# Causal attention block followed by a routed mixture of experts

A Trainium2 kernel in raw Bass, and a series of changes to it. Each change is traced through the code, then its result is given.

The kernel takes four batches of 512 tokens through `attention_block` and then `experts_block`. In attention the tensor engine writes units into a three-slot PSUM `ring`, the scalar and vector engines copy them out, and within a batch `take` holds a unit back until the readers of the unit three places earlier have raised `act_units` and `dve_units`. `values` multiplies masked `probs` with `V` into the two halves of `att_ps`, and `copy_att` empties them. In the experts block Pool splits 28 weight tiles into `w_hi` and `w_lo`, each with two halves of seven tiles, while turns of 14 steps compute the gate, up and down products and add `y_ps` into `ysum`. Semaphore counts that grow over the whole run order the engines.

## The inputs

The reference program's inputs, by name, type and shape:

~~~text
L0_attn_x: float32 [4, 512, 256]
L0_attn_Wq: float32 [256, 256]
L0_attn_Wk: float32 [256, 256]
L0_attn_Wv: float32 [256, 256]
L0_attn_Wo: float32 [256, 256]
L0_ffn_gate_w: float32 [16, 256]
L0_ffn_expert_gate_up: float32 [16, 352, 256]
L0_ffn_expert_down: float32 [16, 256, 176]
L0_ffn_shared_gate_up: float32 [1408, 256]
L0_ffn_shared_down: float32 [256, 704]
L0_ffn_shared_gate_vec: float32 [1, 256]
~~~

## The kernel

This version passes the check below. Parts that the changes do not touch are left out, as marked.

~~~python
from contextlib import ExitStack
import concourse.bass as bass
from concourse import mybir
P = 128
B, S, D = 4, 512, 256
H, DH = 16, 16
TB = S // P
NT = B * TB
KT = D // P
E, K, I, SI = 16, 4, 176, 704
EPS = 1e-5
SLOTS = 6
SR = SLOTS * DH
MR = 3
QR = SR + MR
OCT = 8
QUAD = 4
FT = -(-(E * I + SI) // P)
CH = 7
NCH = FT // CH
GC = E + 1
NEG = -1e30
ALU = mybir.AluOpType
ACT = mybir.ActivationFunctionType
AX = mybir.AxisListType
# ... lines 26 to 28 left out
Q_HI, Q_MID, Q_LOW = slice(0, 3), slice(3, 6, 2), 4
K_HI, K_MID, K_LOW = slice(2, 5), slice(0, 6, 5), 1
SLOT_HI, SLOT_MID = 2, 5
ORDER = [("turn", 0), ("turn", 1), ("qkv", 0), ("turn", 2), ("qkv", 1), ("split", 0), ("stack", 0),
# ... lines 33 to 36 left out
TAIL = ["wo", "turn2", "router", "lturn", "cturn"]
MAXU = [(0, 0, 8, 4), (1, 0, 4, 2), (1, 4, 4, 2)] + [(i, h, 2, 1) for i in (2, 3) for h in range(0, OCT, 2)]
SCU = [(0, 0, 2), (0, 2, 2), (1, 0, 2), (1, 2, 2), (2, 0, 4), (3, 0, 4)]
SC_LAST = [1, 3, 4, 5]
USERS = {"turn": ["AD"], "qkv": ["AD"], "stack": ["A", "D"], "max": ["D"] * len(MAXU), "mturn": ["A"],
         "attend": ["A"] * len(SCU), "wo": ["D", "D"], "turn2": ["AD"], "router": ["A"], "lturn": ["D"],
         "cturn": ["A"], "split": [], "norm": ["D"], "turn1": ["AD"]}
RING = 3
def plan_units():
    first, act, dve = {}, [], []
    a = d = 0
    for stage in ORDER + [(name, 0) for name in TAIL]:
        first[stage] = len(act)
        for who in USERS[stage[0]]:
            a += "A" in who
            d += "D" in who
            act.append(a)
            dve.append(d)
    users = [who for stage in ORDER + [(name, 0) for name in TAIL] for who in USERS[stage[0]]]
    return first, act, dve, users
FIRST, ACT_UPTO, DVE_UPTO, UNIT_USERS = plan_units()
UNITS = len(UNIT_USERS)
ACT_UNITS, DVE_UNITS = ACT_UPTO[-1], DVE_UPTO[-1]
assert UNITS % RING == 0
def apart(eng):
    eng.nop(nofuse=True)
class Steps:
    def __init__(self, engine, sem, per_turn, turn):
        self.engine, self.sem, self.per_turn, self.turn, self.n = engine, sem, per_turn, turn, 0
    def add(self, ins):
        self.n += 1
        ins.then_inc(self.sem, 1)
    def wait(self):
        self.engine.wait_ge(self.sem, self.turn * self.per_turn + self.n)
DVE_STEPS = 52
def attention_block(nc, t, x_in, wqkv_in, wo_in, gw_in, rope_in):
    with ExitStack() as ctx:
        def sb(name, shape, dt=F32):
            return ctx.enter_context(nc.sbuf_tensor(name, shape, dt))
        def sem(name):
            return ctx.enter_context(nc.semaphore(name))
        ring = ctx.enter_context(nc.psum_tensor("ring", [P, RING, 2, 512], F32))
        ring16 = ring[:].rearrange("p r b n -> p r (b n)").bitcast(BF16)
        att_ps = ctx.enter_context(nc.psum_tensor("att_ps", [P, 2, 512], F32))
# ... lines 81 to 92 left out
        QT = sb("QT", [P, H, S], BF16)
        KTt = sb("KTt", [P, H, S], BF16)
        V = sb("V", [P, TB, H, 2 * DH])
# ... lines 96 to 163 left out
        def unit(stage, n=0):
            return (FIRST[stage] + n) % RING
        def wait_unit(eng, b, stage, n=0):
            eng.wait_ge(unit_ready, b * UNITS + FIRST[stage] + n + 1)
        def head_pairs(ap):
            return ap.rearrange("p (h i e) -> p h i e", i=DH // 2, e=2)
        @block.sync
        def _(sp):
            sp.dma_start(t["x"][:, 0:TB, :], x_in[:, 0:TB, :]).then_inc(x_in_sem, 16)
            sp.dma_start(ws_qkv, wqkv_in).then_inc(wstage_in, 16)
            sp.dma_start(rope[:], rope_in).then_inc(const_in, 16)
            sp.dma_start(ws_wo, wo_in).then_inc(wstage_in, 16)
            sp.dma_start(ws_gw, gw_in).then_inc(wstage_in, 16)
            for c in range(1, B):
                sp.wait_ge(x_in_sem, c * 16)
                sp.dma_start(t["x"][:, c * TB:(c + 1) * TB, :],
                             x_in[:, c * TB:(c + 1) * TB, :]).then_inc(x_in_sem, 16)
            with sp.Fori(0, B) as b:
                for g in range(2):
                    sp.wait_ge(act_units, b * ACT_UNITS + ACT_UPTO[FIRST[("mturn", g)]])
                    for part in range(MR):
                        sp.dma_start(QT[SR + part:SR + part + 1, g * OCT:(g + 1) * OCT, :],
                                     nT[part * OCT:(part + 1) * OCT, g, :]).then_inc(nrows_in[g], 16)
        @block.gpsimd
        def _(pool):
            pool.memset(ident[:], 1.0).then_inc(pool_const, 1)
            pool.memset(causal[:], 0.0).then_inc(pool_const, 1)
            pool.memset(lower[:], 1.0).then_inc(pool_const, 1)
            pool.memset(V[:, :, :, DH:2 * DH], 1.0).then_inc(ones_set, 1)
            pool.memset(cparts[:], 0.0).then_inc(ones_set, 1)
            pool.wait_ge(ones_set, 2)
            pool.memset(KTt[SR:P, :, :], 1.0).then_inc(ones_set, 1)
            pool.wait_ge(ones_set, 3)
            pool.wait_ge(pool_const, 3)
            pool.affine_select(out=ident[:], in_=ident[:], pattern=[[1, P]], compare_op=ALU.is_equal, fill=0.0,
                               base=0, channel_multiplier=-1).then_inc(pool_const, 1)
            pool.affine_select(out=causal[:], in_=causal[:], pattern=[[-1, P]], compare_op=ALU.is_ge, fill=NEG,
                               base=0, channel_multiplier=1).then_inc(pool_const, 1)
            pool.affine_select(out=lower[:], in_=lower[:], pattern=[[1, E], [-1, E]], compare_op=ALU.is_gt, fill=0.0,
                               base=0, channel_multiplier=0).then_inc(pool_const, 1)
            pool.wait_ge(pool_const, 6)
            pool.tensor_copy(ident16[:], ident[:]).then_inc(pool_const, 1)
            with pool.Fori(0, B) as b:
                for kind, n in ORDER:
                    if kind == "qkv":
                        pool.wait_ge(dve_units, b * DVE_UNITS + DVE_UPTO[FIRST[(kind, n)]])
                        pool.tensor_tensor(rot[:, n % 2, :], cosd[:, n % 2, :], sind[:, n % 2, :],
                                           ALU.add).then_inc(roped, 1)
                    elif kind == "split":
                        pool.wait_ge(q_mid_ready, 2 * (b * TB + n + 1))
                        r = rest[:, n % 2, :].rearrange("p (h d) -> p h d", d=DH)
                        sk = stack[:, n % 2].rearrange("p h (s d) -> p h s d", d=DH)
                        pool.tensor_tensor(sk[:, 0:H, Q_LOW, :], r[:, 0:H, :], sk[:, 0:H, SLOT_MID, :],
                                           ALU.subtract).then_inc(stack_ready, 1)
                        pool.tensor_tensor(sk[:, H:2 * H, K_LOW, :], r[:, H:2 * H, :], sk[:, H:2 * H, SLOT_MID, :],
                                           ALU.subtract).then_inc(stack_ready, 1)
                    elif kind == "attend":
                        for u, (j, h0, nh) in enumerate(SCU):
                            pool.wait_ge(act_units, b * ACT_UNITS + ACT_UPTO[FIRST[(kind, n)] + u])
                            apart(pool)
                            w = S - j * P
                            slot = (n * len(SCU) + u) % 4
                            stride = 512 if j == 0 else w
                            p = probs[:, slot, 0:nh * stride].rearrange("p (h n) -> p h n", h=nh)[:, :, 0:P]
                            pool.affine_select(out=p, in_=p, pattern=[[0, nh], [1, P]], compare_op=ALU.is_ge,
                                               fill=0.0, base=0, channel_multiplier=-1).then_inc(masked, 1)
        @block.scalar
        def _(act):
            act.wait_ge(wstage_in, 48)
            nc.scalar.copy(wqkv_hi[:], ws_qkv).then_inc(w_hi, 1)
            nc.scalar.copy(wo_hi[:], ws_wo).then_inc(w_hi, 1)
            nc.scalar.copy(gw_hi[:], ws_gw).then_inc(w_hi, 1)
            act.wait_ge(w_lo, 3)
            act.wait_ge(ones_set, 3)
            def norm_root(b, k):
                act.wait_ge(norm_var, b * 3 + k + 1)
                nc.scalar.activation(nw[:], ve[:], ACT.Ln).then_inc(norm_ln, 1)
                act.wait_ge(norm_ln, b * 3 + k + 1)
                nc.scalar.activation(rs[:], nw[:], ACT.Exp, scale=-0.5).then_inc(norm_y, 1)
            def copy_att(b, n):
                act.wait_ge(pv_done, (b * QUAD + n + 1) * TB)
                if n >= 2:
                    wait_unit(act, b, ("norm", n - 2))
                nc.scalar.copy(att[:, n % 2, :], att_ps[:, n % 2, :]).then_inc(att_copied, 1)
            with act.Fori(0, B) as b:
                norm_root(b, 0)
                for kind, n in ORDER:
                    st = (kind, n)
                    if kind == "turn":
                        wait_unit(act, b, st)
                        nc.scalar.copy(xT_hi[:, n % 2], ring[:, unit(st), 0, 0:KT * P].rearrange(
                            "p (k n) -> p k n", k=KT)).then_inc(act_units, 1)
                    elif kind == "qkv":
                        wait_unit(act, b, st)
                        nc.scalar.copy(V[:, n, :, 0:DH], ring[:, unit(st), 1, 0:D].rearrange(
                            "p (h d) -> p h d", d=DH)).then_inc(act_units, 1)
                        act.wait_ge(roped, b * TB + n + 1)
                        if n >= 2:
# ... lines 262 to 264 left out
                        for a, where in ((0, Q_HI), (H, K_HI)):
                            src = r[:, a:a + H, :].unsqueeze(2).to_broadcast([P, H, 3, DH])
                            nc.scalar.copy(sk[:, a:a + H, where, :], src).then_inc(q_hi_ready, 1)
                    elif kind == "stack":
                        wait_unit(act, b, st)
                        nc.scalar.copy(QT[0:SR, :, n * P:(n + 1) * P], ring16[0:SR, unit(st), :].rearrange(
                            "p (h n) -> p h n", h=H)).then_inc(act_units, 1)
                    elif kind == "mturn":
                        wait_unit(act, b, st)
                        nc.scalar.copy(nT[:, n, :], ring16[0:MR * OCT, unit(st), 0:S]).then_inc(act_units, 1)
                    elif kind == "attend":
                        for u, (j, h0, nh) in enumerate(SCU):
                            wait_unit(act, b, st, u)
                            w = S - j * P
                            m = n * len(SCU) + u
                            old = m - 4
                            if old >= 0:
                                act.wait_ge(pv_done, b * QUAD * TB + (old // len(SCU)) * TB
                                            + SCU[old % len(SCU)][0] + 1)
                            src = ring[:, unit(st, u)]
                            if j == 1:
                                src = src[:, :, 0:w]
                                dst = probs[:, m % 4, 0:nh * w].rearrange("p (h n) -> p h n", h=nh)
                            else:
                                src = src.rearrange("p b n -> p (b n)")[:, 0:nh * w]
                                dst = probs[:, m % 4, 0:nh * w]
                            nc.scalar.activation(dst, src, ACT.Exp, scale=float(DH) ** -0.5).then_inc(act_units, 1)
                            if u == 2 and n > 0:
                                copy_att(b, n - 1)
                    elif kind == "norm" and n == QUAD - 1:
                        copy_att(b, n)
                    elif kind == "turn1":
                        wait_unit(act, b, st)
                        nc.scalar.copy(attT_hi[:], ring[:, unit(st)]).then_inc(act_units, 1)
                norm_root(b, 1)
                norm_root(b, 2)
                st = ("turn2", 0)
                wait_unit(act, b, st)
                nc.scalar.copy(t["x2T_hi"][:, :, bass.ds(b * S, S)], ring[:, unit(st)]).then_inc(act_units, 1)
                st = ("router", 0)
                wait_unit(act, b, st)
                nc.scalar.copy(logT[:], ring[:, unit(st), 0, :]).then_inc(act_units, 1)
                act.wait_ge(lcent, b + 1)
                nc.scalar.activation(eprob[:, :, 0:E], eprob[:, :, 0:E], ACT.Exp).then_inc(exp_ready, 1)
                nc.scalar.activation(eprob[:, :, E:GC], logit[:, :, E:GC], ACT.Exp, scale=-1.0).then_inc(exp_ready, 1)
                st = ("cturn", 0)
                wait_unit(act, b, st)
                nc.scalar.copy(t["combT"][:, bass.ds(b * S, S)], ring16[:, unit(st), 0:S]).then_inc(act_units, 1)
        @block.vector
        def _(dve):
            dve.wait_ge(w_hi, 3)
            nc.vector.tensor_tensor(wqkv_lo[:], ws_qkv, wqkv_hi[:].bitcast(F32), ALU.subtract).then_inc(w_lo, 1)
            nc.vector.tensor_tensor(wo_lo[:], ws_wo, wo_hi[:].bitcast(F32), ALU.subtract).then_inc(w_lo, 1)
            nc.vector.tensor_tensor(gw_lo[:], ws_gw, gw_hi[:].bitcast(F32), ALU.subtract).then_inc(w_lo, 1)
            dve.wait_ge(const_in, 16)
            dve.wait_ge(pool_const, 7)
            dve.wait_ge(ones_set, 3)
            x_all = t["x"]
            with dve.Fori(0, B) as b:
                step = Steps(dve, dve_step, DVE_STEPS, b)
                def norm_scale(k, sources):
                    apart(dve)
                    for s in range(TB):
                        ins = nc.vector.bn_stats(stats[:, s, :], sources[s])
                    step.add(ins)
                    step.wait()
                    apart(dve)
                    for s in range(TB):
                        ins = nc.vector.bn_aggr(mv[:, s, :], stats[:, s, :])
                    step.add(ins)
                    step.wait()
                    nc.vector.tensor_scalar(ve[:], mv[:, :, 1], EPS, None, ALU.add).then_inc(norm_var, 1)
                    dve.wait_ge(norm_y, b * 3 + k + 1)
                    step.add(nc.vector.tensor_tensor(nw[:], rs[:], rs[:], ALU.mult))
                    step.wait()
                    step.add(nc.vector.tensor_tensor(nw[:], nw[:], ve[:], ALU.mult))
                    step.wait()
                    step.add(nc.vector.tensor_scalar(nw[:], nw[:], -0.5, 1.5, ALU.mult, ALU.add))
                    step.wait()
                    step.add(nc.vector.tensor_tensor(rs[:], rs[:], nw[:], ALU.mult))
                    step.wait()
                dve.wait_ge(x_in_sem, (b + 1) * 16)
                norm_scale(0, [x_all[:, bass.ds(b * TB + s, 1), :].rearrange("p o n -> p (o n)") for s in range(TB)])
                for s in range(TB):
                    nc.vector.tensor_scalar(xn[:, s, :],
                                            x_all[:, bass.ds(b * TB + s, 1), :].rearrange("p o n -> p (o n)"),
                                            mv[:, s, 0:1], rs[:, s:s + 1], ALU.subtract,
                                            ALU.mult).then_inc(xn_ready, 1)
                for kind, n in ORDER:
                    st = (kind, n)
                    if kind == "turn":
                        dve.wait_ge(act_units, b * ACT_UNITS + ACT_UPTO[FIRST[st]])
                        nc.vector.tensor_tensor(xT_lo[:, n % 2], ring[:, unit(st), 0, 0:KT * P].rearrange(
                            "p (k n) -> p k n", k=KT), xT_hi[:, n % 2].bitcast(F32), ALU.subtract
                        ).then_inc(dve_units, 1)
                    elif kind == "qkv":
                        wait_unit(dve, b, st)
# ... lines 362 to 372 left out
                        for e in range(2):
                            ins = nc.vector.tensor_tensor(sd[:, :, :, e], qk[:, :, :, 1 - e],
                                                          sin[:, :, :, e].to_broadcast(wide), ALU.mult)
                        ins.then_inc(dve_units, 1)
                    elif kind == "split":
                        dve.wait_ge(q_hi_ready, 2 * (b * TB + n + 1))
# ... lines 379 to 386 left out
                    elif kind == "stack":
                        wait_unit(dve, b, st, 1)
                        nc.vector.tensor_copy(KTt[0:SR, :, n * P:(n + 1) * P], ring16[0:SR, unit(st, 1), :].rearrange(
                            "p (h n) -> p h n", h=H)).then_inc(dve_units, 1)
                    elif kind == "max":
                        for u, (i, h0, nh, hb) in enumerate(MAXU):
# ... lines 393 to 396 left out
                            nc.vector.tensor_reduce(nmax[:, i, h:h + nh].rearrange("p (b h) -> p b h", h=hb), src,
                                                    AX.X, ALU.max, negate=True).then_inc(dve_units, 1)
                        o = slice(n * OCT, (n + 1) * OCT)
                        dve.wait_ge(dve_units, b * DVE_UNITS + DVE_UPTO[FIRST[st] + len(MAXU) - 1])
                        step.add(nc.vector.tensor_copy(nparts[:, :, n, 0, :], nmax[:, :, o]))
                        step.wait()
# ... lines 403 to 409 left out
                    elif kind == "norm":
# ... lines 411 to 414 left out
                        nc.vector.tensor_tensor(
                            attn[:, :, n * QUAD * DH:(n + 1) * QUAD * DH].rearrange("p s (a d) -> p s a d", a=QUAD),
                            o[:, :, :, 0:DH], rsum[:, n % 2].unsqueeze(3).to_broadcast([P, TB, QUAD, DH]),
                            ALU.mult).then_inc(dve_units, 1)
                    elif kind == "turn1":
                        dve.wait_ge(act_units, b * ACT_UNITS + ACT_UPTO[FIRST[st]])
                        nc.vector.tensor_tensor(attT_lo[:], ring[:, unit(st)], attT_hi[:].bitcast(F32),
                                                ALU.subtract).then_inc(dve_units, 1)
                st = ("wo", 0)
                wait_unit(dve, b, st, 1)
# ... lines 425 to 428 left out
                for s in range(TB):
# ... lines 430 to 433 left out
                    if s % 2:
                        ins.then_inc(dve_units, 1)
                dve.wait_ge(dve_units, b * DVE_UNITS + DVE_UPTO[FIRST[st] + 1])
                step.wait()
                for s in range(TB):
# ... lines 439 to 443 left out
                for s in range(TB):
                    nc.vector.tensor_scalar(xn[:, s, :],
                                            x_all[:, bass.ds(b * TB + s, 1), :].rearrange("p o n -> p (o n)"),
                                            mv[:, s, 0:1], rs[:, s:s + 1], ALU.subtract,
                                            ALU.mult).then_inc(xn2_ready, 1)
                st = ("turn2", 0)
                dve.wait_ge(act_units, b * ACT_UNITS + ACT_UPTO[FIRST[st]])
                nc.vector.tensor_tensor(t["x2T_lo"][:, :, bass.ds(b * S, S)], ring[:, unit(st)],
                                        t["x2T_hi"][:, :, bass.ds(b * S, S)].bitcast(F32),
                                        ALU.subtract).then_inc(dve_units, 1)
                st = ("lturn", 0)
                wait_unit(dve, b, st)
                nc.vector.tensor_copy(logit[:], ring[:, unit(st), 0, :].rearrange(
                    "p (s n) -> p s n", s=TB)[:, :, 0:GC]).then_inc(dve_units, 1)
                dve.wait_ge(dve_units, b * DVE_UNITS + DVE_UPTO[FIRST[st]])
                wide = [P, TB, E]
                step.add(nc.vector.tensor_reduce(small[:, 1, :], logit[:, :, 0:E], AX.X, ALU.max))
# ... lines 461 to 510 left out
        def _(pe):
            pe.wait_ge(pool_const, 7)
            pe.wait_ge(ones_set, 3)
            pe.wait_ge(w_lo, 3)
            def values(b, n, j):
                pe.wait_ge(masked, b * QUAD * len(SCU) + n * len(SCU) + SC_LAST[j] + 1)
                if j == 0 and n >= 2:
                    pe.wait_ge(att_copied, b * QUAD + n - 1)
                w = S - j * P
                for a in range(QUAD):
                    u = next(u for u, (jj, h0, nh) in enumerate(SCU) if jj == j and h0 <= a < h0 + nh)
                    slot = (n * len(SCU) + u) % 4
                    o = (a - SCU[u][1]) * w
                    ins = nc.tensor.matmul(att_ps[32 * a:32 * a + 32, n % 2, j * P:S], V[:, j, n * QUAD + a, :],
                                           probs[:, slot, o:o + w], start=(j == 0), stop=(j == TB - 1))
                ins.then_inc(pv_done, 1)
            with pe.Fori(0, B) as b:
                def take(stage, n=0):
                    u = FIRST[stage] + n
                    v = u - RING
                    if v >= 0:
                        who, a, d = UNIT_USERS[v], ACT_UPTO[v], DVE_UPTO[v]
                        if "A" in who:
                            pe.wait_ge(act_units, b * ACT_UNITS + a)
                        if "D" in who:
                            pe.wait_ge(dve_units, b * DVE_UNITS + d)
                    return u % RING
                def products(out, left, right, first, last):
                    for i, (l, r) in enumerate(((0, 0), (0, 1), (1, 0))):
                        ins = nc.tensor.matmul(out, left[l], right[r], start=first and i == 0, stop=last and i == 2)
                    return ins
                for kind, n in ORDER:
                    st = (kind, n)
# ... lines 544 to 550 left out
                    elif kind == "qkv":
                        pe.wait_ge(act_units, b * ACT_UNITS + ACT_UPTO[FIRST[("turn", n)]])
                        pe.wait_ge(dve_units, b * DVE_UNITS + DVE_UPTO[FIRST[("turn", n)]])
                        r = take(st)
                        for bank, cols in ((0, slice(0, 2 * D)), (1, slice(2 * D, 3 * D))):
# ... lines 556 to 568 left out
                    elif kind == "max":
                        if n == 0:
                            pe.wait_ge(act_units, b * ACT_UNITS + ACT_UPTO[FIRST[("stack", TB - 1)] + 1])
                            pe.wait_ge(dve_units, b * DVE_UNITS + DVE_UPTO[FIRST[("stack", TB - 1)] + 1])
                        for u, (i, h0, nh, hb) in enumerate(MAXU):
                            r = take(st, u)
# ... lines 575 to 590 left out
                    elif kind == "attend":
                        pe.wait_ge(nrows_in[n * QUAD // OCT], (b + 1) * 16 * MR)
                        todo = list(enumerate(SC_LAST))
                        for u, (j, h0, nh) in enumerate(SCU):
# ... lines 595 to 606 left out
                    elif kind == "norm":
                        pe.wait_ge(att_copied, b * QUAD + n + 1)
                        r = take(st)
                        for s in range(TB):
# ... lines 611 to 613 left out
                    elif kind == "turn1":
                        pe.wait_ge(dve_units, b * DVE_UNITS + DVE_UPTO[FIRST[("norm", QUAD - 1)]])
                        r = take(st)
                        for s in range(TB):
# ... lines 618 to 621 left out
                st = ("wo", 0)
                pe.wait_ge(act_units, b * ACT_UNITS + ACT_UPTO[FIRST[("turn1", 0)]])
                pe.wait_ge(dve_units, b * DVE_UNITS + DVE_UPTO[FIRST[("turn1", 0)]])
                for s in range(TB):
                    if s % 2 == 0:
# ... lines 627 to 642 left out
                st = ("router", 0)
                pe.wait_ge(act_units, b * ACT_UNITS + ACT_UPTO[FIRST[("turn2", 0)]])
                pe.wait_ge(dve_units, b * DVE_UNITS + DVE_UPTO[FIRST[("turn2", 0)]])
                r = take(st)
                for k in range(KT):
# ... lines 648 to 651 left out
                st = ("lturn", 0)
                pe.wait_ge(act_units, b * ACT_UNITS + ACT_UPTO[FIRST[("router", 0)]])
                r = take(st)
                for s in range(TB):
                    ins = nc.tensor.transpose(ring[:, r, 0, s * P:(s + 1) * P], logT[:, s * P:(s + 1) * P], ident[:])
                ins.then_inc(unit_ready, 1)
                st = ("cturn", 0)
                pe.wait_ge(cparts_ready, b + 1)
                r = take(st)
                for s in range(TB):
                    ins = nc.tensor.transpose(ring16[:, r, s * P:(s + 1) * P], cparts[:, s, :], ident16[:])
                ins.then_inc(unit_ready, 1)
                pe.wait_ge(act_units, (b + 1) * ACT_UNITS)
                pe.wait_ge(dve_units, (b + 1) * DVE_UNITS)
def experts_block(nc, t, w_in, sel_in, out):
    with ExitStack() as ctx:
        def sb(name, shape, dt=F32):
            return ctx.enter_context(nc.sbuf_tensor(name, shape, dt))
        def sem(name):
            return ctx.enter_context(nc.semaphore(name))
        def pb(name, shape):
            return ctx.enter_context(nc.psum_tensor(name, shape, F32))
        GU = 2 * KT * P
# ... lines 675 to 677 left out
        y_ps = pb("y_ps", [P, TB, D])
        w_stage = sb("w_stage", [P, 2, GU + D])
        w_hi = sb("w_hi_sb", [P, 2, CH, GU + D], F32R)
        w_lo = sb("w_lo_sb", [P, 2, CH, GU + D], F32R)
        select = sb("select", [P, FT, P], BF16)
        silu = sb("silu", [P, 2, S])
        weighted = sb("weighted", [P, 2, S])
        hid = sb("hid", [P, 2, S])
        hid_hi = sb("hid_hi", [P, 2, S], F32R)
        hid_lo = sb("hid_lo", [P, 2, S], F32R)
        ysum = sb("ysum", [P, NT, D])
        stats = sb("ystats", [P, NT, 6])
        mv = sb("ymv", [P, NT, 2])
        rs = sb("yrs", [P, NT])
        shift = sb("yshift", [P, NT])
        stage_in = [sem(f"stage_in{i}") for i in range(2)]
        select_in = sem("select_in")
        whi_done = sem("whi_done")
        wlo_done = sem("wlo_done")
        gate_ready = sem("gate_ready")
        up_ready = sem("up_ready")
        silu_done = sem("silu_done")
        weighted_done = sem("weighted_done")
        hid_done = sem("hid_done")
        hid_hi_done = sem("hid_hi_done")
        hid_lo_done = sem("hid_lo_done")
        down_done = sem("down_done")
        y_added = sem("y_added")
        y_step = sem("y_step")
        y_var = sem("y_var")
        y_root = sem("y_root")
        y_out = sem("y_out")
        out_stored = sem("out_stored")
        PAIR = 2 * CH
        assert NCH % 2 == 0 and B % 2 == 0
        block = ctx.enter_context(nc.Block())
        def turns(eng):
            with eng.Fori(0, NCH // 2) as cc:
                for par in range(2):
                    chunk = cc * 2 + par
                    with eng.Fori(0, B // 2) as gp:
                        yield par, chunk, chunk * (B // 2) + gp, gp
        @block.sync
        def _(sp):
            sp.dma_start(select[:], sel_in).then_inc(select_in, 16)
            for a in range(2):
                sp.dma_start(w_stage[:, a, :], w_in[a]).then_inc(stage_in[a], 16)
            with sp.Fori(1, FT // 2) as i:
                for a in range(2):
                    sp.wait_ge(wlo_done, i * 2 + a - 1)
                    sp.dma_start(w_stage[:, a, :], w_in[bass.ds(i * 2 + a, 1), :, :].rearrange(
                        "o p n -> (o p) n")).then_inc(stage_in[a], 16)
            for b in range(B):
                sp.wait_ge(y_out, b + 1)
                sp.dma_start(out[:, b * TB:(b + 1) * TB, :], ysum[:, b * TB:(b + 1) * TB, :]).then_inc(out_stored, 16)
            sp.wait_ge(out_stored, 16 * B)
        @block.gpsimd
        def _(pool):
            pool.memset(ysum[:], 0.0).then_inc(y_added, 1)
            with pool.Fori(0, NCH // 2) as cc:
                for k in range(PAIR):
                    par, j = k // CH, k % CH
                    tile = cc * PAIR + k
                    pool.wait_ge(stage_in[k % 2], (cc * CH + k // 2 + 1) * 16)
                    if k == CH:
                        pool.wait_ge(y_added, cc * 2 * B + 1)
                    apart(pool)
                    pool.tensor_copy(w_hi[:, par, j, :], w_stage[:, k % 2, :]).then_inc(whi_done, 1)
                    pool.wait_ge(whi_done, tile + 1)
                    pool.tensor_tensor(w_lo[:, par, j, :], w_stage[:, k % 2, :], w_hi[:, par, j, :].bitcast(F32),
                                       ALU.subtract).then_inc(wlo_done, 1)
                pool.wait_ge(down_done, (cc * 2 + 1) * B * CH)
        @block.scalar
        def _(act):
            for par, chunk, turn, gp in turns(act):
                def high(k):
                    n = turn * PAIR + k
                    act.wait_ge(hid_done, n + 1)
                    if k >= 2:
                        act.wait_ge(down_done, n - 1)
                    nc.scalar.copy(hid_hi[:, k % 2, :], hid[:, k % 2, :]).then_inc(hid_hi_done, 1)
                for k in range(PAIR):
                    n = turn * PAIR + k
                    if k:
                        high(k - 1)
                    act.wait_ge(gate_ready, n + 1)
                    if k >= 2:
                        act.wait_ge(weighted_done, n - 1)
                    nc.scalar.activation(silu[:, k % 2, :], gate_ps[:, k % 2, :], ACT.Silu).then_inc(silu_done, 1)
                high(PAIR - 1)
            act.wait_ge(y_var, 1)
            nc.scalar.activation(rs[:], rs[:], ACT.Sqrt).then_inc(y_root, 1)
        @block.vector
        def _(dve):
            dve.wait_ge(y_added, 1)
            for par, chunk, turn, gp in turns(dve):
                def low(k):
                    n = turn * PAIR + k
                    dve.wait_ge(hid_hi_done, n + 1)
                    nc.vector.tensor_tensor(hid_lo[:, k % 2, :], hid[:, k % 2, :], hid_hi[:, k % 2, :].bitcast(F32),
                                            ALU.subtract).then_inc(hid_lo_done, 1)
                def add_y(gi):
                    n = turn * PAIR + gi * CH + CH
                    dve.wait_ge(down_done, n)
                    ys = ysum[:, bass.ds((gp * 2 + gi) * TB, TB), :]
                    nc.vector.tensor_tensor(ys, ys, y_ps[:], ALU.add).then_inc(y_added, 1)
                for k in range(PAIR):
                    n = turn * PAIR + k
                    if k:
                        low(k - 1)
                    dve.wait_ge(silu_done, n + 1)
                    nc.vector.tensor_tensor(weighted[:, k % 2, :], silu[:, k % 2, :], comb_ps[:, k % 2, :],
                                            ALU.mult).then_inc(weighted_done, 1)
                    if k == CH:
                        add_y(0)
                    dve.wait_ge(up_ready, n + 1)
                    dve.wait_ge(weighted_done, n + 1)
                    nc.vector.tensor_tensor(hid[:, k % 2, :], weighted[:, k % 2, :], up_ps[:, k % 2, :],
                                            ALU.mult).then_inc(hid_done, 1)
                low(PAIR - 1)
                add_y(1)
            count = 0
            def link(ins):
                nonlocal count
                count += 1
                ins.then_inc(y_step, 1)
                dve.wait_ge(y_step, count)
            dve.wait_ge(y_added, NCH * B + 1)
            for i in range(NT):
                ins = nc.vector.bn_stats(stats[:, i, :], ysum[:, i, :])
            link(ins)
            for i in range(NT):
                ins = nc.vector.bn_aggr(mv[:, i, :], stats[:, i, :])
            link(ins)
            nc.vector.tensor_scalar(rs[:], mv[:, :, 1], EPS, None, ALU.add).then_inc(y_var, 1)
            dve.wait_ge(y_root, 1)
            link(nc.vector.reciprocal(rs[:], rs[:]))
            link(nc.vector.scalar_tensor_tensor(out=shift[:], in0=mv[:, :, 0], scalar=-1.0, in1=rs[:], op0=ALU.mult,
                                                op1=ALU.mult))
            for b in range(B):
                for i in range(b * TB, (b + 1) * TB):
                    ins = nc.vector.scalar_tensor_tensor(out=ysum[:, i, :], in0=ysum[:, i, :], scalar=rs[:, i:i + 1],
                                                         in1=t["x"][:, i, :], op0=ALU.mult, op1=ALU.add)
                link(ins)
                for i in range(b * TB, (b + 1) * TB):
                    ins = nc.vector.tensor_scalar(ysum[:, i, :], ysum[:, i, :], shift[:, i:i + 1], None, ALU.add)
                ins.then_inc(y_out, 1)
        @block.tensor
        def _(pe):
            pe.wait_ge(select_in, 16)
            for par, chunk, turn, gp in turns(pe):
                def down(k):
                    n = turn * PAIR + k
                    j = k % CH
                    pe.wait_ge(hid_lo_done, n + 1)
                    if j == 0:
                        pe.wait_ge(y_added, turn * 2 + k // CH + 1)
                    for s in range(TB):
                        cols = slice(s * P, (s + 1) * P)
                        for i, (l, r) in enumerate(((hid_hi, w_hi), (hid_hi, w_lo), (hid_lo, w_hi))):
                            ins = nc.tensor.matmul(y_ps[:, s, :], l[:, k % 2, cols], r[:, par, j, GU:GU + D],
                                                   start=(j == 0 and i == 0 and s % 2 == 0), stop=(j == CH - 1 and i == 2),
                                                   skip_group_check=True)
                    ins.then_inc(down_done, 1)
                for k in range(PAIR):
                    n = turn * PAIR + k
                    j, gi = k % CH, k // CH
                    batch = bass.ds((gp * 2 + gi) * S, S)
                    pe.wait_ge(wlo_done, chunk * CH + j + 1)
                    if k >= 2:
                        pe.wait_ge(weighted_done, n - 1)
                    nc.tensor.matmul(comb_ps[:, k % 2, :], select[:, bass.ds(chunk * CH + j, 1), :].rearrange(
                        "p o n -> p (o n)"), t["combT"][:, batch], start=True, stop=True)
                    for half, ps in ((0, gate_ps), (1, up_ps)):
                        if half and k >= 2:
                            pe.wait_ge(hid_done, n - 1)
                        for c in range(KT):
                            cols = slice((half * KT + c) * P, (half * KT + c + 1) * P)
                            for i, (l, r) in enumerate(((w_hi, "x2T_hi"), (w_hi, "x2T_lo"), (w_lo, "x2T_hi"))):
                                ins = nc.tensor.matmul(ps[:, k % 2, :], l[:, par, j, cols], t[r][:, c, batch],
                                                       start=(c == 0 and i == 0), stop=(c == KT - 1 and i == 2))
                        ins.then_inc(up_ready if half else gate_ready, 1)
                    if k:
                        down(k - 1)
                down(PAIR - 1)
def build(nc, x, wqkv, wo, gw, rope, w, sel, out):
    with ExitStack() as ctx:
        t = {
            "x": ctx.enter_context(nc.sbuf_tensor("x_all", [P, NT, D], F32)),
            "x2T_hi": ctx.enter_context(nc.sbuf_tensor("x2T_hi", [P, KT, B * S], F32R)),
            "x2T_lo": ctx.enter_context(nc.sbuf_tensor("x2T_lo", [P, KT, B * S], F32R)),
            "combT": ctx.enter_context(nc.sbuf_tensor("combT", [P, B * S], BF16)),
        }
        attention_block(nc, t, x, wqkv, wo, gw, rope)
        experts_block(nc, t, w, sel, out)
def kernel(L0_attn_x, L0_attn_Wq, L0_attn_Wk, L0_attn_Wv, L0_attn_Wo, L0_ffn_gate_w, L0_ffn_expert_gate_up,
# ... lines 874 to 877 left out
    def tiles_of_rows(a, n):
        return np.ascontiguousarray(a.reshape(n, P, -1).transpose(1, 0, 2))
# ... lines 880 to 893 left out
    def inner(gate_up, n):
        return gate_up.reshape(-1, 2, n, D)
# ... lines 896 to 913 left out
    for name, a in (("x", x), ("wqkv", wqkv), ("wo", wo), ("gw", gw), ("rope", rope), ("w", w), ("sel", sel)):
        arrays[f"in_{name}_dram"] = a
        args[name] = nc.dram_tensor(f"in_{name}_dram", a.shape, mybir.dt.from_np(a.dtype), kind="ExternalInput").ap()
    out = nc.dram_tensor("out_dram", (P, NT, D), F32, kind="ExternalOutput").ap()
# ... lines 918 to 922 left out
~~~

## The check

Each version is built for the chip and then run in the instruction-level simulator with its race detector on. The run must end, and the outputs must be finite and agree with the reference within bounds. A version can fail by a data race (a PSUM bank conflict among them), a semaphore race, a deadlock, NaN or inf, wrong values, a read of memory that it has not written, or a refusal by the build. The simulator fills memory that was never written with NaN and refuses most reads of bytes that still belong to an earlier tile.

## Change 1, to the kernel above

~~~diff
--- before.py
+++ after.py
@@ -681,7 +681,7 @@
         w_lo = sb("w_lo_sb", [P, 2, CH, GU + D], F32R)
         select = sb("select", [P, FT, P], BF16)
         silu = sb("silu", [P, 2, S])
-        weighted = sb("weighted", [P, 2, S])
+        act_up = sb("act_up", [P, 2, S])
         hid = sb("hid", [P, 2, S])
         hid_hi = sb("hid_hi", [P, 2, S], F32R)
         hid_lo = sb("hid_lo", [P, 2, S], F32R)
@@ -697,7 +697,7 @@
         gate_ready = sem("gate_ready")
         up_ready = sem("up_ready")
         silu_done = sem("silu_done")
-        weighted_done = sem("weighted_done")
+        act_up_done = sem("act_up_done")
         hid_done = sem("hid_done")
         hid_hi_done = sem("hid_hi_done")
         hid_lo_done = sem("hid_lo_done")
@@ -758,12 +758,12 @@
                     nc.scalar.copy(hid_hi[:, k % 2, :], hid[:, k % 2, :]).then_inc(hid_hi_done, 1)
                 for k in range(PAIR):
                     n = turn * PAIR + k
+                    act.wait_ge(gate_ready, n + 1)
+                    if k >= 2:
+                        act.wait_ge(act_up_done, n - 1)
+                    nc.scalar.activation(silu[:, k % 2, :], gate_ps[:, k % 2, :], ACT.Silu).then_inc(silu_done, 1)
                     if k:
                         high(k - 1)
-                    act.wait_ge(gate_ready, n + 1)
-                    if k >= 2:
-                        act.wait_ge(weighted_done, n - 1)
-                    nc.scalar.activation(silu[:, k % 2, :], gate_ps[:, k % 2, :], ACT.Silu).then_inc(silu_done, 1)
                 high(PAIR - 1)
             act.wait_ge(y_var, 1)
             nc.scalar.activation(rs[:], rs[:], ACT.Sqrt).then_inc(y_root, 1)
@@ -783,16 +783,16 @@
                     nc.vector.tensor_tensor(ys, ys, y_ps[:], ALU.add).then_inc(y_added, 1)
                 for k in range(PAIR):
                     n = turn * PAIR + k
+                    dve.wait_ge(up_ready, n + 1)
+                    dve.wait_ge(silu_done, n + 1)
+                    nc.vector.tensor_tensor(act_up[:, k % 2, :], silu[:, k % 2, :], up_ps[:, k % 2, :],
+                                            ALU.mult).then_inc(act_up_done, 1)
                     if k:
                         low(k - 1)
-                    dve.wait_ge(silu_done, n + 1)
-                    nc.vector.tensor_tensor(weighted[:, k % 2, :], silu[:, k % 2, :], comb_ps[:, k % 2, :],
-                                            ALU.mult).then_inc(weighted_done, 1)
                     if k == CH:
                         add_y(0)
-                    dve.wait_ge(up_ready, n + 1)
-                    dve.wait_ge(weighted_done, n + 1)
-                    nc.vector.tensor_tensor(hid[:, k % 2, :], weighted[:, k % 2, :], up_ps[:, k % 2, :],
+                    dve.wait_ge(act_up_done, n + 1)
+                    nc.vector.tensor_tensor(hid[:, k % 2, :], act_up[:, k % 2, :], comb_ps[:, k % 2, :],
                                             ALU.mult).then_inc(hid_done, 1)
                 low(PAIR - 1)
                 add_y(1)
@@ -845,18 +845,20 @@
                     batch = bass.ds((gp * 2 + gi) * S, S)
                     pe.wait_ge(wlo_done, chunk * CH + j + 1)
                     if k >= 2:
-                        pe.wait_ge(weighted_done, n - 1)
-                    nc.tensor.matmul(comb_ps[:, k % 2, :], select[:, bass.ds(chunk * CH + j, 1), :].rearrange(
-                        "p o n -> p (o n)"), t["combT"][:, batch], start=True, stop=True)
+                        pe.wait_ge(act_up_done, n - 1)
                     for half, ps in ((0, gate_ps), (1, up_ps)):
-                        if half and k >= 2:
-                            pe.wait_ge(hid_done, n - 1)
                         for c in range(KT):
                             cols = slice((half * KT + c) * P, (half * KT + c + 1) * P)
-                            for i, (l, r) in enumerate(((w_hi, "x2T_hi"), (w_hi, "x2T_lo"), (w_lo, "x2T_hi"))):
-                                ins = nc.tensor.matmul(ps[:, k % 2, :], l[:, par, j, cols], t[r][:, c, batch],
+                            for i, (l, r) in enumerate((("w_hi", "x2T_hi"), ("w_hi", "x2T_lo"), ("w_lo", "x2T_hi"))):
+                                left = w_hi if l == "w_hi" else w_lo
+                                ins = nc.tensor.matmul(ps[:, k % 2, :], left[:, par, j, cols], t[r][:, c, batch],
                                                        start=(c == 0 and i == 0), stop=(c == KT - 1 and i == 2))
-                        ins.then_inc(up_ready if half else gate_ready, 1)
+                        if half == 0:
+                            ins.then_inc(gate_ready, 1)
+                    if k >= 2:
+                        pe.wait_ge(hid_done, n - 1)
+                    nc.tensor.matmul(comb_ps[:, k % 2, :], select[:, bass.ds(chunk * CH + j, 1), :].rearrange(
+                        "p o n -> p (o n)"), t["combT"][:, batch], start=True, stop=True).then_inc(up_ready, 1)
                     if k:
                         down(k - 1)
                 down(PAIR - 1)
~~~

The change multiplies `silu` by `up_ps` first and by `comb_ps` second, renames `weighted` to `act_up`, and reorders three engines' work to match. Two things are to be checked: whether the `act_up_done` and `hid_done` waits cover every reader of `gate_ps`, `up_ps` and `comb_ps` before each rewrite, and whether `high`, `low`, `add_y` and `down` can each proceed in the new order.

`act_up_done` at `n - 1` means that the `act_up` multiply of step `n - 2` is over. It read that step's `up_ps` half, and it waited for `silu_done` at `n - 1`, so the Silu read of `gate_ps` is over too. `hid_done` at `n - 1` covers the multiply that read `comb_ps`. For `k` = 0 and 1 the tensor engine has passed the earlier turn's `down(PAIR - 1)`, whose `hid_lo_done` count follows the last `hid`. `up_ready` now sits on the `comb_ps` matmul. The Trainium skill's TensorE page states that matmuls complete in program order, so it covers the `up_ps` matmuls as well.

At step `k` the tensor engine issues gate, up and comb before `down(k - 1)`, and waits only for step `k - 2` and for `wlo_done`, whose Pool waits the change leaves alone. Silu `k` and `act_up` `k` can then run. `high(k - 1)` needs `hid` of step `k - 1` and the down of `k - 3`; `low(k - 1)` follows and frees `down(k - 1)`. At `k` = 7, `add_y(0)` stands after `low(6)`, which lets `down(6)` bring `down_done` to `turn * 14 + 7`.

Verdict: it passes the check.

Result: the version passed the check.

## Change 2, on top of change 1

~~~diff
--- before.py
+++ after.py
@@ -278,9 +278,8 @@
                             w = S - j * P
                             m = n * len(SCU) + u
                             old = m - 4
-                            if old >= 0:
-                                act.wait_ge(pv_done, b * QUAD * TB + (old // len(SCU)) * TB
-                                            + SCU[old % len(SCU)][0] + 1)
+                            done = (old // len(SCU)) * TB + SCU[old % len(SCU)][0] + 1 if old >= 0 else 0
+                            act.wait_ge(pv_done, b * QUAD * TB + done)
                             src = ring[:, unit(st, u)]
                             if j == 1:
                                 src = src[:, :, 0:w]
@@ -661,8 +660,6 @@
                 for s in range(TB):
                     ins = nc.tensor.transpose(ring16[:, r, s * P:(s + 1) * P], cparts[:, s, :], ident16[:])
                 ins.then_inc(unit_ready, 1)
-                pe.wait_ge(act_units, (b + 1) * ACT_UNITS)
-                pe.wait_ge(dve_units, (b + 1) * DVE_UNITS)
 def experts_block(nc, t, w_in, sel_in, out):
     with ExitStack() as ctx:
         def sb(name, shape, dt=F32):
@@ -692,6 +689,7 @@
         shift = sb("yshift", [P, NT])
         stage_in = [sem(f"stage_in{i}") for i in range(2)]
         select_in = sem("select_in")
+        ysum_zero = sem("ysum_zero")
         whi_done = sem("whi_done")
         wlo_done = sem("wlo_done")
         gate_ready = sem("gate_ready")
@@ -733,14 +731,14 @@
             sp.wait_ge(out_stored, 16 * B)
         @block.gpsimd
         def _(pool):
-            pool.memset(ysum[:], 0.0).then_inc(y_added, 1)
+            pool.memset(ysum[:], 0.0).then_inc(ysum_zero, 1)
             with pool.Fori(0, NCH // 2) as cc:
                 for k in range(PAIR):
                     par, j = k // CH, k % CH
                     tile = cc * PAIR + k
                     pool.wait_ge(stage_in[k % 2], (cc * CH + k // 2 + 1) * 16)
                     if k == CH:
-                        pool.wait_ge(y_added, cc * 2 * B + 1)
+                        pool.wait_ge(down_done, cc * 2 * B * CH)
                     apart(pool)
                     pool.tensor_copy(w_hi[:, par, j, :], w_stage[:, k % 2, :]).then_inc(whi_done, 1)
                     pool.wait_ge(whi_done, tile + 1)
@@ -769,7 +767,7 @@
             nc.scalar.activation(rs[:], rs[:], ACT.Sqrt).then_inc(y_root, 1)
         @block.vector
         def _(dve):
-            dve.wait_ge(y_added, 1)
+            dve.wait_ge(ysum_zero, 1)
             for par, chunk, turn, gp in turns(dve):
                 def low(k):
                     n = turn * PAIR + k
@@ -802,7 +800,7 @@
                 count += 1
                 ins.then_inc(y_step, 1)
                 dve.wait_ge(y_step, count)
-            dve.wait_ge(y_added, NCH * B + 1)
+            dve.wait_ge(y_added, NCH * B)
             for i in range(NT):
                 ins = nc.vector.bn_stats(stats[:, i, :], ysum[:, i, :])
             link(ins)
@@ -831,7 +829,7 @@
                     j = k % CH
                     pe.wait_ge(hid_lo_done, n + 1)
                     if j == 0:
-                        pe.wait_ge(y_added, turn * 2 + k // CH + 1)
+                        pe.wait_ge(y_added, turn * 2 + k // CH)
                     for s in range(TB):
                         cols = slice(s * P, (s + 1) * P)
                         for i, (l, r) in enumerate(((hid_hi, w_hi), (hid_hi, w_lo), (hid_lo, w_hi))):
~~~

The change drops the tensor engine's waits at each batch's end, signals the `ysum` memset through `ysum_zero`, and revises the `pv_done`, `y_added` and Pool `down_done` waits. Two things are to be checked: whether the next batch's first `ring` units are written only after the previous batch's readers finish, and whether each new expert-block count covers the work it guards.

`assert UNITS % RING == 0` makes a batch's first units, turn 0, turn 1 and qkv 0, reuse the slots of `router`, `lturn` and `cturn`. The tensor engine waits for the scalar copy of `router` before it issues `lturn`. It waits for `cparts_ready` before `cturn`, and `cparts`, filled in lines left out, holds weights derived from `logit`, the vector copy of `lturn`. The qkv 0 branch waits for `act_units` at `b * ACT_UNITS + 1`, past the `cturn` copy. Each slot is free when it is rewritten.

`add_y` raises `y_added` twice a turn, 16 times in 8 turns, which is `NCH * B`. Group `turn * 2 + k // CH` of `down` writes `y_ps` after that many adds. `ysum_zero` comes from Pool's first instruction. `down_done` grows by 14 a turn, 28 a chunk. At `k == CH`, `cc * 56` covers chunk `2 * cc - 1`, the last user of half 1. The wait ending the `cc` body, `(cc * 2 + 1) * 28`, covers chunk `2 * cc` for half 0. The `pv_done` count `b * 16` was already reached in `copy_att(b - 1, 3)`.

Verdict: it passes the check.

Result: the version passed the check.

## Change 3, on top of change 2

~~~diff
--- before.py
+++ after.py
@@ -513,8 +513,8 @@
             pe.wait_ge(w_lo, 3)
             def values(b, n, j):
                 pe.wait_ge(masked, b * QUAD * len(SCU) + n * len(SCU) + SC_LAST[j] + 1)
-                if j == 0 and n >= 2:
-                    pe.wait_ge(att_copied, b * QUAD + n - 1)
+                if j == 0:
+                    pe.wait_ge(att_copied, b * QUAD + max(n - 1, 0))
                 w = S - j * P
                 for a in range(QUAD):
                     u = next(u for u, (jj, h0, nh) in enumerate(SCU) if jj == j and h0 <= a < h0 + nh)
@@ -533,6 +533,9 @@
                             pe.wait_ge(act_units, b * ACT_UNITS + a)
                         if "D" in who:
                             pe.wait_ge(dve_units, b * DVE_UNITS + d)
+                    else:
+                        pe.wait_ge(act_units, b * ACT_UNITS)
+                        pe.wait_ge(dve_units, b * DVE_UNITS)
                     return u % RING
                 def products(out, left, right, first, last):
                     for i, (l, r) in enumerate(((0, 0), (0, 1), (1, 0))):
@@ -718,11 +721,9 @@
         @block.sync
         def _(sp):
             sp.dma_start(select[:], sel_in).then_inc(select_in, 16)
-            for a in range(2):
-                sp.dma_start(w_stage[:, a, :], w_in[a]).then_inc(stage_in[a], 16)
-            with sp.Fori(1, FT // 2) as i:
+            with sp.Fori(0, FT // 2) as i:
                 for a in range(2):
-                    sp.wait_ge(wlo_done, i * 2 + a - 1)
+                    sp.wait_ge(wlo_done, i * 2) if a == 0 else sp.wait_ge(wlo_done, i * 2)
                     sp.dma_start(w_stage[:, a, :], w_in[bass.ds(i * 2 + a, 1), :, :].rearrange(
                         "o p n -> (o p) n")).then_inc(stage_in[a], 16)
             for b in range(B):
~~~

The change adds batch-start waits to `take`, widens the `att_copied` wait in `values`, and loads every `w_stage` tile in one loop waiting on `wlo_done`. Two things are to be checked: whether `wlo_done` at `i * 2` covers the last read of each `w_stage` half and is reachable, and whether the batch-start counts in `take` are reachable before that batch's first units.

Tile `2 * i + a` goes into half `a`, which last held tile `2 * i + a - 2`. Pool reads a tile in `tensor_copy` and then in the subtraction that raises `wlo_done`. A count of `i * 2` therefore means that tiles 0 to `2 * i - 1` have been read, which includes both tiles about to be overwritten. All of them were loaded in earlier passes, and at `i` = 0 the count is 0. Pool's own waits need no later tile: the end of `cc` = 0 asks for `down_done` 28, which is chunk 0, and `k == CH` in `cc` = 1 asks for 56, which is tiles 0 to 13.

In `take` the `else` branch serves `u` = 0, 1 and 2. `b * ACT_UNITS` and `b * DVE_UNITS` count earlier batches only. Their last items are the scalar copy of `cturn` and the vector copy of `lturn`, and the tensor engine issued both units before it entered batch `b`.

For `n` = 0 and 1 the `att_copied` count `b * 4` was already waited for in `norm` 3 of the batch before; for 2 and 3 it is unchanged.

Verdict: it passes the check.

Result: the version passed the check.

## Change 4, to the kernel above

~~~diff
--- before.py
+++ after.py
@@ -514,8 +514,8 @@
             pe.wait_ge(w_lo, 3)
             def values(b, n, j):
                 pe.wait_ge(masked, b * QUAD * len(SCU) + n * len(SCU) + SC_LAST[j] + 1)
-                if j == 0 and n >= 2:
-                    pe.wait_ge(att_copied, b * QUAD + n - 1)
+                if j == 0:
+                    pe.wait_ge(att_copied, b * QUAD + max(n - 1, 0))
                 w = S - j * P
                 for a in range(QUAD):
                     u = next(u for u, (jj, h0, nh) in enumerate(SCU) if jj == j and h0 <= a < h0 + nh)
@@ -534,6 +534,9 @@
                             pe.wait_ge(act_units, b * ACT_UNITS + a)
                         if "D" in who:
                             pe.wait_ge(dve_units, b * DVE_UNITS + d)
+                    else:
+                        pe.wait_ge(act_units, b * ACT_UNITS)
+                        pe.wait_ge(dve_units, b * DVE_UNITS)
                     return u % RING
                 def products(out, left, right, first, last):
                     for i, (l, r) in enumerate(((0, 0), (0, 1), (1, 0))):
~~~

The change makes `take` wait for all earlier batches' `act_units` and `dve_units` on the first `RING` units, and makes `values` wait on `att_copied` for every `n` at `j == 0`. Two things are to be checked: whether the counts in the new `else` branch are reached without that batch's own units, and whether `copy_att` can raise `att_copied` to each count `values` asks for.

At the end of a batch the tensor engine runs `pe.wait_ge(act_units, (b + 1) * ACT_UNITS)` and the same for `dve_units`. Seen from batch `b`, the pass before ended with exactly `b * ACT_UNITS` and `b * DVE_UNITS`. The `else` branch, which serves `u` = 0, 1 and 2, asks for these two numbers again. In batch 0 they are 0. The batch's own first unit would only add one above them, so neither wait leans on work behind it.

`values` writes `att_ps` half `n % 2`. For `n` = 0 and 1 the last readers of the halves are `copy_att(b - 1, 2)` and `copy_att(b - 1, 3)`, which bring `att_copied` to `4 * b - 1` and `4 * b`; the new count `b * QUAD` covers both. The tensor engine already waited for `4 * b` in the `norm` branch with `n` = 3 of batch `b - 1`, through `b * QUAD + n + 1`. For `n` = 2 and 3, `max(n - 1, 0)` is `n - 1`, so the counts `4 * b + 1` and `4 * b + 2` are the former ones and cover `copy_att(b, 0)` and `copy_att(b, 1)`.

Verdict: it passes the check.

Result: the version passed the check.

## Change 5, on top of change 2

~~~diff
--- before.py
+++ after.py
@@ -513,8 +513,8 @@
             pe.wait_ge(w_lo, 3)
             def values(b, n, j):
                 pe.wait_ge(masked, b * QUAD * len(SCU) + n * len(SCU) + SC_LAST[j] + 1)
-                if j == 0 and n >= 2:
-                    pe.wait_ge(att_copied, b * QUAD + n - 1)
+                if j == 0:
+                    pe.wait_ge(att_copied, b * QUAD + max(n - 1, 0))
                 w = S - j * P
                 for a in range(QUAD):
                     u = next(u for u, (jj, h0, nh) in enumerate(SCU) if jj == j and h0 <= a < h0 + nh)
@@ -533,6 +533,9 @@
                             pe.wait_ge(act_units, b * ACT_UNITS + a)
                         if "D" in who:
                             pe.wait_ge(dve_units, b * DVE_UNITS + d)
+                    else:
+                        pe.wait_ge(act_units, b * ACT_UNITS)
+                        pe.wait_ge(dve_units, b * DVE_UNITS)
                     return u % RING
                 def products(out, left, right, first, last):
                     for i, (l, r) in enumerate(((0, 0), (0, 1), (1, 0))):
@@ -767,7 +770,7 @@
             nc.scalar.activation(rs[:], rs[:], ACT.Sqrt).then_inc(y_root, 1)
         @block.vector
         def _(dve):
-            dve.wait_ge(ysum_zero, 1)
+            dve.wait_ge(y_added, 1)
             for par, chunk, turn, gp in turns(dve):
                 def low(k):
                     n = turn * PAIR + k
~~~

The change makes the vector engine start the experts on `y_added` instead of `ysum_zero`, and adds batch-start waits to `take` and an `att_copied` wait to `values`. Two things are to be checked: whether `y_added` can reach 1 without instructions queued behind that wait, and whether the `act_units` and `dve_units` counts in `take` are reached without that batch's own units.

In the version it starts from, Pool's `pool.memset(ysum[:], 0.0)` raises `ysum_zero`, and `y_added` rises in `add_y`. `add_y` is vector work inside the `turns(dve)` loop, and `dve.wait_ge(y_added, 1)` stands before that loop. `y_added` starts at 0, so the vector engine waits for an instruction of its own that is queued behind the wait.

The other engines run until they need it. The tensor engine issues gate, up and comb for `k` = 0 and 1, then `down(0)` wants `hid_lo_done` 1 from the vector engine's `low(0)`. The scalar engine does Silu 0 and 1, then `high(0)` wants `hid_done` 1. Pool splits 14 tiles and then wants `down_done` 28, which needs `down`. The sync engine at `i` = 8, `a` = 0 wants `wlo_done` 15 while it stands at 14. Each wait leads back to the vector engine.

The counts in `take` are sound: `b * ACT_UNITS` and `b * DVE_UNITS` end with the copies of `cturn` and `lturn` of batch `b - 1`, units issued before batch `b`. The attention block finishes, and the experts block stops at its first vector wait.

Verdict: it deadlocks.

Result: the version deadlocked.

~~~text
DeadlockException: Deadlock detected!
simulate(): machine quiescent with 6 timeline(s) still parked — deadlock:
  Core 0: DVE waits for an instruction of its own.
  The program has branches, so an instruction said to be still to come may never run.
  Core 0: DVE is stuck at I-2540 (RegisterMove): y_added (Sem145) is 0 and must be >= 1. DVE I-2626 (TensorTensor, kernel.py:784) would add 1, but comes 44 instructions after this wait, on the same engine; 3 more instructions would add to it.
  Core 0: ACT is stuck at I-2306 (TensorCopy, kernel.py:759): hid_done (Sem141) is 0 and must be >= 1. DVE I-2563 (TensorTensor, kernel.py:796) would add 1, but comes 8 instructions after I-2540, where DVE is stuck; 27 more instructions would add to it.
[cut]
~~~

## Change 6, on top of change 2

~~~diff
--- before.py
+++ after.py
@@ -308,7 +308,8 @@
                 nc.scalar.activation(eprob[:, :, E:GC], logit[:, :, E:GC], ACT.Exp, scale=-1.0).then_inc(exp_ready, 1)
                 st = ("cturn", 0)
                 wait_unit(act, b, st)
-                nc.scalar.copy(t["combT"][:, bass.ds(b * S, S)], ring16[:, unit(st), 0:S]).then_inc(act_units, 1)
+                nc.scalar.copy(t["combT"][0:MR * GC, bass.ds(b * S, S)],
+                               ring16[0:MR * GC, unit(st), 0:S]).then_inc(act_units, 1)
         @block.vector
         def _(dve):
             dve.wait_ge(w_hi, 3)
@@ -322,12 +323,10 @@
             with dve.Fori(0, B) as b:
                 step = Steps(dve, dve_step, DVE_STEPS, b)
                 def norm_scale(k, sources):
-                    apart(dve)
                     for s in range(TB):
                         ins = nc.vector.bn_stats(stats[:, s, :], sources[s])
                     step.add(ins)
                     step.wait()
-                    apart(dve)
                     for s in range(TB):
                         ins = nc.vector.bn_aggr(mv[:, s, :], stats[:, s, :])
                     step.add(ins)
@@ -513,8 +512,8 @@
             pe.wait_ge(w_lo, 3)
             def values(b, n, j):
                 pe.wait_ge(masked, b * QUAD * len(SCU) + n * len(SCU) + SC_LAST[j] + 1)
-                if j == 0 and n >= 2:
-                    pe.wait_ge(att_copied, b * QUAD + n - 1)
+                if j == 0:
+                    pe.wait_ge(att_copied, b * QUAD + max(n - 1, 0))
                 w = S - j * P
                 for a in range(QUAD):
                     u = next(u for u, (jj, h0, nh) in enumerate(SCU) if jj == j and h0 <= a < h0 + nh)
@@ -533,6 +532,9 @@
                             pe.wait_ge(act_units, b * ACT_UNITS + a)
                         if "D" in who:
                             pe.wait_ge(dve_units, b * DVE_UNITS + d)
+                    else:
+                        pe.wait_ge(act_units, b * ACT_UNITS)
+                        pe.wait_ge(dve_units, b * DVE_UNITS)
                     return u % RING
                 def products(out, left, right, first, last):
                     for i, (l, r) in enumerate(((0, 0), (0, 1), (1, 0))):
~~~

The change copies only the first `MR * GC` partitions into `combT`, removes both `apart(dve)` calls from `norm_scale`, and revises the `take` and `values` waits. Two things are to be checked: whether `bn_stats` and `bn_aggr` stay ordered after the work they depend on, and whether every `combT` partition that the `comb_ps` matmul reads has been written.

`apart` issues `eng.nop(nofuse=True)`. The Trainium skill's PSUM page says that the sequencer runs a nop and waits only until earlier instructions are dispatched, so the two calls never ordered a completion. The first `bn_stats` group of a batch stands behind `dve.wait_ge(x_in_sem, (b + 1) * 16)`. The `bn_aggr` group stands behind `step.wait()`, which waits for the last `bn_stats` of a strict FIFO queue. The diff removes no wait of any group, so this place holds.

`MR * GC` is 3 * 17 = 51. The copy after `cturn` filled all 128 partitions of `combT` for the batch's 512 columns. It now fills partitions 0 to 50, in each of the four batches, and partitions 51 to 127 lose the line that wrote them. `act_units` still rises by one, so the attention block runs on to its end.

In the experts block the first matmul into `comb_ps`, at turn 0 and `k` = 0, takes `t["combT"][:, batch]` as its moving operand. That is 128 partitions, 77 of them never written. The contraction runs over all partitions, and a zero in `select` would not cancel a NaN there.

Verdict: it reads memory that it has not written, or goes out of bounds.

Result: the version read memory that it had not written, or went out of bounds.

~~~text
RuntimeError: Attempt to read data for sbuf tensor combT (id: 9) accessed memory that's partially uninitialized
~~~
